# A change to a kernel

A Trainium2 kernel in raw Bass. Each change is traced through the code before it is run; then its result is given, and at the end why.

## The inputs

From the reference program:

~~~python
kernel_name = 'mk_seq_preln_d1_jaxref_r8_3629d3'
~~~

The reference program's inputs, by name, type and shape:

~~~text
L0_attn_x: float32 [8, 512, 128]
L0_attn_norm_w: float32 [128]
L0_attn_W_in: float32 [512, 128]
L0_attn_conv_w: float32 [256, 1, 4]
L0_attn_conv_b: float32 [256]
L0_attn_W_dt: float32 [256, 256]
L0_attn_b_dt: float32 [256]
L0_attn_W_B: float32 [16, 256]
L0_attn_W_C: float32 [16, 256]
L0_attn_A_log: float32 [256, 16]
L0_attn_D_param: float32 [256]
L0_attn_W_out: float32 [128, 256]
L0_attn_residual_scale: float32 []
L0_ffn_Wg: float32 [128, 16]
L0_ffn_w1: float32 [16, 128, 512]
L0_ffn_w2: float32 [16, 512, 128]
~~~

## The kernel

This version passes the check below. Parts that the changes do not touch are left out, as marked.

~~~python
from contextlib import ExitStack
import concourse.bass as bass
from concourse import mybir
ALU = mybir.AluOpType
ACT = mybir.ActivationFunctionType
AX_X = mybir.AxisListType.X
F32 = mybir.dt.float32
BF16 = mybir.dt.bfloat16
I32 = mybir.dt.int32
P = 128
SEG = 10
SLOT = SEG + 1
SPW = 6
HALF = 3
WIN = SPW * SEG
COLS = WIN + 1
TAPS = 4
GRID = WIN + TAPS
# ... lines 19 to 27 left out
def mamba_moe(nc, x, norm_w, W_in, conv_w, conv_b, W_dt, b_dt, W_B, W_C, A_log, D_param, W_out,
              residual_scale, Wg, w1, w2, out):
    B, T, DM = x.shape
    DI, NST = A_log.shape
    E, _, F = w1.shape
# ... lines 33 to 35 left out
    NSEG = (T + SEG - 1) // SEG
    NWIN = (NSEG + SPW - 1) // SPW
    TILES = B * GRID // P
    TOK = B * T
    NT = TOK // P
    CAP = (TOK + E - 1) // E
    FC = F // P
    CT = CAP // P
    assert DM == P and TILES * P == 512 and CAP == 256 and NWIN == 9 and B * SEG * H == 160
    BS = B * SEG
    GRAN = [(0, 82), (82, 128), (128, 210), (210, ROWS)]
    NG = len(GRAN)
# ... lines 48 to 56 left out
    with ExitStack() as ctx:
        def sb(name, shape, dt=F32):
            return ctx.enter_context(nc.sbuf_tensor(name, shape, dt))
        def sem(name):
            return ctx.enter_context(nc.semaphore(name))
# ... lines 62 to 69 left out
        rows_d = dram("rows_d", (TOK, 2 * DM))
# ... lines 71 to 100 left out
        iota_i = sb("iota_i", [P, P], I32)
        z = sb("z", [P, H * NST * B * WIN])
# ... lines 103 to 146 left out
        def bank(k):
            return ps[:, k, :]
        def bankc(k):
            return ps[:, k, 0:B * COLS]
        def upper_half(t):
            return t.bitcast(BF16).rearrange("p (c two) -> p c two", two=2)[:, :, 1]
        def region(G):
            if G % 2:
                return ps[:, 2, :]
            return ps[:, 0:2, :].rearrange("p k c -> p (k c)")
        sq_b = sqb[:].rearrange("p (b r) -> p b r", r=SQC)
        sq_r = sqb[:].rearrange("p (b r) -> p r b", r=SQC)
        zrow = z[:].rearrange("p (r b t) -> p r b t", r=H * NST, b=B)
        zall = z[:].rearrange("p (r t) -> p r t", t=WIN)
        nat = z[:, 0:18 * P].rearrange("p (k c) -> p k c", c=P)
        win_n = z[:, 18 * P:22 * P].rearrange("p (k c) -> p k c", c=P)
        ld_tap = sem("ld_tap"); ld_small = sem("ld_small"); ld_cb = sem("ld_cb"); ld_wd = sem("ld_wd"); ld_wo = sem("ld_wo")
        ld_bc = sem("ld_bc"); ld_x0 = sem("ld_x0"); ld_x1 = sem("ld_x1"); ld_x = sem("ld_x"); ld_xx = sem("ld_xx")
        ld_bb = [sem(f"ld_bb{r}") for r in range(RING)]; ld_b0 = sem("ld_b0")
        ld_cc = [sem(f"ld_cc{r}") for r in range(RING)]
        ld_cd = [sem(f"ld_cd{r}") for r in range(2)]; st_c0 = sem("st_c0"); ld_cq = sem("ld_cq"); st_cd = sem("st_cd")
        st_b = sem("st_b"); st_c = sem("st_c"); st_b0 = sem("st_b0"); st_xx = sem("st_xx")
        st_x1 = sem("st_x1"); st_lg = sem("st_lg")
        const_pool = sem("const_pool"); const_dve = sem("const_dve"); asc_s = sem("asc_s")
        taps_a = sem("taps_a"); taps_v = sem("taps_v"); wtr_done = sem("wtr_done"); nwh_s = sem("nwh_s")
        w_x0 = sem("w_x0"); w_x1 = sem("w_x1"); w_rest = sem("w_rest"); w_out = sem("w_out")
        ln_first = sem("ln_first")
        rs_s = sem("rs_s"); da_zero = sem("da_zero")
        ln_stat = sem("ln_stat"); ln_small = sem("ln_small"); xx_made = sem("xx_made"); xn_ready = sem("xn_ready")
        xT_done = sem("xT_done"); xnT_ready = sem("xnT_ready")
        xh_done = sem("xh_done"); th_done = sem("th_done"); cb_split = sem("cb_split"); g_done = sem("g_done"); tg_done = sem("tg_done")
        xc_ready = sem("xc_ready"); sg_made = sem("sg_made")
        dt_done = sem("dt_done"); bc_done = sem("bc_done"); dt_read = sem("dt_read");
        ln_step = sem("ln_step"); dt_step = sem("dt_step")
        cs_ready = sem("cs_ready"); cs_split = sem("cs_split"); bsb_ready = sem("bsb_ready"); b0_ready = sem("b0_ready")
        u_done = sem("u_done")
        tanh_done = sem("tanh_done")
        exp_done = sem("exp_done"); bm_done = sem("bm_done"); gscan = sem("gscan")
        sq_done = sem("sq_done"); nrm_done = sem("nrm_done")
        s8_ready = sem("s8_ready"); fac_done = sem("fac_done")
        rec_done = sem("rec_done")
        h0_ready = sem("h0_ready"); cb_done = sem("cb_done"); cm_done = sem("cm_done"); cp_done = sem("cp_done")
        y_done = sem("y_done"); yg_done = sem("yg_done"); pre_done = sem("pre_done")
        last_root = sem("last_root"); h2_last = sem("h2_last"); op_done = sem("op_done"); x1_done = sem("x1_done"); st2_done = sem("st2_done")
        rstd2_done = sem("rstd2_done"); h2_ready = sem("h2_ready"); h2T_done = sem("h2T_done")
        h2T_ready = sem("h2T_ready"); lg_done = sem("lg_done"); lg_ready = sem("lg_ready")
        stat_step = sem("stat_step"); stat2_step = sem("stat2_step")
        N_SMALL = 5
        LAST_SEGS = NSEG - SPW * (NWIN - 1)
        LS = NSEG - 1
        LAST_STEPS = T - SEG * LS
        assert LAST_STEPS == 2
        last_done = sem("last_done"); cp_last = sem("cp_last")
        def steps(S):
            return LAST_STEPS if S == LS else SEG
        def residual(o):
            return (xx, xnb) if o == NWIN - 1 else (xxr, h2b)
        def turned(o):
            return xnT_h2 if o == NWIN - 1 else h2T
        def logits(o):
            return lg_last if o == NWIN - 1 else lgb
        def lg_place(o):
            if o < NWIN - 2:
                return YB, LCOL
            return (PB, CBANK[0])[o - NWIN + 2], 0
        def place_of(S):
            return S // SPW, S % SPW
        xnT_h2 = xnT[:].rearrange("p b t -> p (b t)").rearrange("p (i m) -> p i m", m=P)
        lg_last = thx[:, 1, 0:TILES * E].rearrange("p (i e) -> p i e", e=E)
        rstd_last = lnp[:, 0, :]
        dAf = scr[:]
        hf_ = h[:].rearrange("p r c -> p (r c)")
        NS = E * CT
        def take(area, start, *shape):
            n = 1
            for d in shape:
                n *= d
            flat = area[:, start:start + n]
            names = "abcd"[:len(shape)]
            pat = " ".join(names)
# ... lines 227 to 233 stand in the diff
        w1s, o = take(z, o, WR, F)
        w2s, o = take(z, o, WR, FC, DM)
        ohlo, o = take(z, o, NT * P // 2)
        ohlo = ohlo.bitcast(BF16).rearrange("p (q l k) -> p q l k", l=P, k=LOK)
        iofull, o = take(z, o, LOK * P // 2)
        iofull = iofull.bitcast(BF16).rearrange("p (l k) -> p l k", k=LOK)
        iot, o = take(z, o, NT * NS // 2)
        iot = iot.bitcast(BF16).rearrange("p (c k) -> p c k", k=NT)
        hTs, o = take(hf_, 0, 2, FC, CAP)
        xTs, o = take(hf_, o, 2, CAP)
        ohhi, o = take(hf_, o, NT * NS // 2)
        ohhi = ohhi.bitcast(BF16).rearrange("p (c k) -> p c k", k=NT)
        idw, o = take(hf_, o, NT * NS)
        idw = idw.bitcast(BF16).rearrange("p (f c k) -> p f c k", f=2, c=NS)
        gtw, o = take(hf_, o, NT * NS * 3 // 2)
        gtw = gtw.bitcast(BF16).rearrange("p (f c k) -> p f c k", f=3, c=NS)
        o = 0
        lga, o = take(dAf, o, NT * E)
        em, o = take(dAf, o, NT * E)
        ex, o = take(dAf, o, NT * E)
        cand, o = take(dAf, o, NT * E)
        def half(o, n):
            t, o = take(dAf, o, n // 2)
            return t.bitcast(BF16), o
        ohe, o = half(o, NT * E)
        eq, o = half(o, NT * E)
        pick, o = half(o, NT * E)
        iomk, o = half(o, NT * E)
        iome, o = half(o, NT * E)
        cum, o = take(dAf, o, NT * E)
        keep, o = take(dAf, o, NT * E)
        mx, o = take(dAf, o, NT)
        im, o = half(o, NT)
        loc, o = take(dAf, o, NT)
        upper, o = take(dAf, o, NT)
        tile_no, o = half(o, NT)
        lo, o = half(o, NT)
        se, o = take(dAf, o, NT)
        gw, o = take(dAf, o, NT)
        part1, o = take(dAf, o, 1)
        place, o = half(o, NT)
        held, o = take(dAf, o, NS)
        gparts, o = take(dAf, o, 3 * NT // 2)
        gparts = gparts.bitcast(BF16).rearrange("p (f k) -> p f k", f=3)
        iol, o = take(dAf, o, P)
        empty, o = take(dAf, o, NS)
        gs, o = take(dAf, o, NS)
        tot = bst[:].rearrange("p i c -> p (i c)")[:, 0:E]
# ... lines 282 to 294 stand in the diff
        gtw_done = sem("gtw_done"); slots_done = sem("slots_done"); gates_done = sem("gates_done")
        gs_ready = sem("gs_ready"); idx_ready = sem("idx_ready")
        xeT_done = sem("xeT_done"); xeT_ready = sem("xeT_ready"); up_done = sem("up_done")
        relu_a = sem("relu_a"); relu_b = sem("relu_b"); down_done = sem("down_done")
        fin_made = sem("fin_made")
        def sp_tail(sp):
            sp.wait_ge(exp_done, NG * NSEG)
            def load_w1(e, k):
                sp.dma_start(w1s[:, k, :], w1[bass.ds(e, 1)].rearrange("o m f -> (o m) f")).then_inc(ld_w1[k], 16)
            def load_w2(e, k):
                sp.dma_start(w2s[:, k], w2[bass.ds(e, 1)].rearrange("o (c p) m -> (o p) c m", p=P)).then_inc(ld_w2[k], 16)
            for e in range(WR):
                load_w1(e, e)
                load_w2(e, e)
            for e in range(E - WR):
                sp.wait_ge(up_done, 2 * (e + 1))
                load_w1(e + WR, e % WR)
                sp.wait_ge(down_done, e + 1)
                load_w2(e + WR, e % WR)
            sp.wait_ge(scattered, 16 * NS)
        def pool_tail(pool):
            def gather(e):
                for t in range(CT):
                    i = CT * e + t
                    pool.indirect_dma_start(xs[:, e, t, :], None, rows_d,
                                            bass.IndirectOffsetOnAxis(ap=gidx[:, i:i + 1], axis=0),
                                            bounds_check=TOK - 1, oob_is_err=False).then_inc(gathered[e], 16)
            def scatter(e):
                for t in range(CT):
                    i = CT * e + t
# ... lines 325 to 330 stand in the diff
                gather(e)
            pool.wait_ge(idx_ready, 2)
            for e in range(E):
                pool.wait_ge(fin_made, e + 1)
                scatter(e)
                if e + AHEAD < E:
                    gather(e + AHEAD)
        def act_tail(act):
            act.wait_ge(iol_ready, 1)
            act.copy(iofull, iol.unsqueeze(2).to_broadcast([P, P, LOK])).then_inc(full_ready, 1)
            act.wait_ge(em_ready, 1)
            act.activation(ex, em, ACT.Exp).then_inc(ex_done, 1)
            act.wait_ge(hi_ready, 1)
            act.activation(idw[:, 0], ohhi, ACT.Identity, scale=part1).then_inc(hi_ready, 1)
            def turn_in(e, q):
                act.wait_ge(xeT_done, e + 1)
                at_least(act, up_done, 2 * (e - 1))
                act.copy(xTs[:, q, :], ps[:, q, 0:CAP]).then_inc(xeT_ready, 1)
            def relu(e, q):
                act.wait_ge(up_done, 2 * e + 1)
                at_least(act, down_done, e - 1)
                act.activation(hTs[:, q, 0:2].rearrange("p c s -> p (c s)"), ps[:, 2 + 2 * q, :],
                               ACT.Relu).then_inc(relu_a, 1)
            turn_in(0, 0)
            for e in range(1, E):
                turn_in(e, e % 2)
                relu(e - 1, (e - 1) % 2)
            relu(E - 1, (E - 1) % 2)
        def route_step(dve, n):
            def step(ins):
                n[0] += 1
                ins.then_inc(rt, 1)
                dve.wait_ge(rt, n[0])
            return step
        def route_consts(dve, n):
            step = route_step(dve, n)
            dve.tensor_copy(part1, sidx[:, 0:1])
            dve.memset(keep, 1.0)
            dve.tensor_copy(iol, iota_i[:]).then_inc(iol_ready, 1)
            dve.wait_ge(iol_ready, 1)
            step(dve.memset(keep.rearrange("p (e k) -> p e k", k=NT)[:, :, 0], 0.0))
            dve.tensor_scalar(iomk.rearrange("p (k e) -> p k e", e=E), iol[:, 0:E].unsqueeze(1).to_broadcast([P, NT, E]),
                              float(-E), None, ALU.add)
            dve.tensor_scalar(iome.rearrange("p (e k) -> p e k", k=NT), iol[:, 0:E].unsqueeze(2).to_broadcast([P, E, NT]),
                              float(-E), None, ALU.add)
            dve.tensor_copy(place, iol[:, 0:NT])
            step(dve.tensor_scalar(iot, iol[:, 0:NS].unsqueeze(2).to_broadcast([P, NS, NT]), float(-NS), None, ALU.add))
        def dve_tail(dve, n):
            v3 = lambda t: t.rearrange("p (k e) -> p k e", e=E)
            e3 = lambda t: t.rearrange("p (e k) -> p e k", k=NT)
            step = route_step(dve, n)
            dve.wait_ge(ld_lg, 16)
            step(dve.tensor_reduce(mx, v3(lga), AX_X, ALU.max))
            step(dve.tensor_tensor(v3(eq), v3(lga), mx.unsqueeze(2).to_broadcast([P, NT, E]), ALU.is_equal))
            step(dve.tensor_tensor(pick, eq, iomk, ALU.mult))
            step(dve.tensor_reduce(im, v3(pick), AX_X, ALU.min))
            step(dve.tensor_tensor(e3(ohe), e3(iome), im.unsqueeze(1).to_broadcast([P, E, NT]), ALU.is_equal))
            step(dve.tensor_tensor_scan(cum, keep, ohe, 0.0, ALU.mult, ALU.add))
            dve.tensor_copy(tot, e3(cum)[:, :, NT - 1]).then_inc(tot_ready, 1)
            dve.tensor_tensor(v3(em), v3(lga), mx.unsqueeze(2).to_broadcast([P, NT, E]), ALU.subtract).then_inc(em_ready, 1)
            dve.wait_ge(pre_mm, 1)
            dve.tensor_scalar(totp, ps[:, PRE, 0:E], -1.0, None, ALU.add).then_inc(pre_read, 1)
            dve.wait_ge(pre_read, 1)
            step(dve.tensor_tensor(e3(cand), e3(cum), totp.unsqueeze(2).to_broadcast([P, E, NT]), ALU.add))
            step(dve.tensor_tensor(v3(cum).rearrange("p k e -> p e k"), e3(cand), e3(ohe), ALU.mult))
            step(dve.tensor_reduce(loc, v3(cum), AX_X, ALU.add))
            step(dve.tensor_scalar(upper, loc, float(P), None, ALU.is_ge))
            dve.scalar_tensor_tensor(out=tile_no, in0=im, scalar=float(CT), in1=upper, op0=ALU.mult, op1=ALU.add)
            step(dve.scalar_tensor_tensor(out=lo, in0=upper, scalar=float(-P), in1=loc, op0=ALU.mult, op1=ALU.add))
            dve.tensor_tensor(ohhi, iot, tile_no.unsqueeze(1).to_broadcast([P, NS, NT]), ALU.is_equal).then_inc(hi_ready, 1)
            dve.wait_ge(hi_ready, 1)
            dve.tensor_tensor(idw[:, 1], ohhi, place.unsqueeze(1).to_broadcast([P, NS, NT]), ALU.mult).then_inc(places_in, 1)
            dve.wait_ge(full_ready, 1)
            for q in range(NT // LOK):
                dve.tensor_tensor(ohlo[:, q], iofull, lo[:, q * LOK:(q + 1) * LOK].unsqueeze(1).to_broadcast([P, P, LOK]),
                                  ALU.is_equal).then_inc(lo_ready, 1)
            dve.wait_ge(slots_done, 1)
            step(dve.tensor_reduce(held, ps[:, SLOTS, 0:2 * NS].rearrange("p (f c) -> p c f", c=NS), AX_X, ALU.add))
            dve.tensor_scalar(gidx[:], held, float(-NT), 0.0, ALU.add, ALU.max).then_inc(idx_ready, 1)
            dve.wait_ge(ex_done, 1)
# ... lines 411 to 426 left out
            def take_out(e):
                dve.wait_ge(down_done, e + 1)
                dve.wait_ge(gathered[e], 16 * CT)
                for t in range(CT):
                    kept = xs[:, e, t, DM:2 * DM]
                    ins = dve.scalar_tensor_tensor(out=kept, in0=ps[:, 6 + e % 2, t * P:(t + 1) * P],
                                                   scalar=gs[:, CT * e + t:CT * e + t + 1], in1=kept,
# ... lines 434 to 446 left out
        def pe_tail(pe):
# ... lines 448 to 463 left out
            def turn(e, k):
                pe.wait_ge(gathered[e], 16 * CT)
                at_least(pe, xeT_ready, e - 1)
                for t in range(CT):
                    ins = pe.transpose(ps[:, k, t * P:(t + 1) * P], xs[:, e, t, 0:DM], ident[:])
# ... lines 469 to 482 left out
            def down(e, k):
# ... lines 484 to 488 left out
                for t in range(CT):
# ... lines 490 to 513 left out
        def _(sp):
# ... lines 515 to 529 left out
            for q in range(2):
                sp.dma_start(xxr[q * GRID:(q + 1) * GRID, :, :], xq[q, WIN - 3:WIN - 3 + GRID]).then_inc(ld_x1, 16)
# ... lines 532 to 569 left out
            def load_x(v):
                sp.wait_ge(xx_made, 1 if v == 2 else v)
                sp.wait_ge(xn_ready, 1 if v == 2 else v)
                t0 = WIN * v - 3
# ... lines 574 to 576 left out
            def load_xx(o):
                at_least(sp, st_x1, 96 * o)
                sp.wait_ge(st_xx, 16 * (o + 1))
                sp.dma_start(xxr[:].rearrange("p i m -> p (i m)"), xx_d[o]).then_inc(ld_xx, 16)
            def store_out(o, n):
                if o < NWIN - 1:
                    sp.wait_ge(h2_ready, o + 1)
# ... lines 584 to 586 left out
                for buf, dst, width, c0 in ((nrm2, rows_d, 2 * DM, 0), (res, rows_d, 2 * DM, DM), (res, outr, DM, 0)):
                    for q in range(2):
                        d = dst[bass.ds(WIN * o + q * T, (TILES - 1) * 2 * T + n), c0:c0 + DM]
                        d = bass.AP(tensor=d.tensor, offset=d.offset,
                                    ap=[[width, n], [2 * T * width, TILES], [1, DM]])
                        sp.dma_start(d, buf[q * GRID + 3:q * GRID + 3 + n, :, :]).then_inc(st_x1, 16)
            def store_lg(o, n):
                sp.wait_ge(lg_ready, o + 1)
                for q in range(2):
                    d = lg_d[bass.ds(WIN * o + q * T, (TILES - 1) * 2 * T + n), :]
                    d = bass.AP(tensor=d.tensor, offset=d.offset,
# ... lines 598 to 615 left out
            for S in range(NSEG):
# ... lines 617 to 619 left out
                if S + 2 < NSEG:
                    spread_b(S + 2)
                if S + 1 < NSEG:
# ... lines 623 to 626 left out
                if s == 0 and w >= 2:
                    store_lg(w - 2, WIN)
# ... lines 629 to 637 left out
                if s == (3 if w == NWIN - 1 else 4) and w >= 1:
                    store_out(w - 1, WIN)
            store_lg(NWIN - 2, WIN)
            store_lg(NWIN - 1, T - WIN * (NWIN - 1))
            sp.wait_ge(st_lg, 32 * NWIN)
            sp.dma_start(lga, lg_d.rearrange("(p k) e -> p (k e)", p=P)).then_inc(ld_lg, 16)
            store_out(NWIN - 1, T - WIN * (NWIN - 1))
            sp_tail(sp)
            sp.wait_ge(st_x1, 96 * NWIN)
        @block.gpsimd
        def _(pool):
            pool.memset(ident[:], 0.0).then_inc(const_pool, 1)
            pool.wait_ge(const_pool, 1)
            pool.affine_select(out=ident[:], in_=ident[:], compare_op=ALU.not_equal, fill=1.0, base=0,
                               pattern=[[-1, P]], channel_multiplier=1).then_inc(const_pool, 1)
# ... lines 653 to 671 left out
                                            lnp[:, 0:2, :], ALU.mult))
                    step(pool.tensor_tensor(a1, lnp[:, 0, :], ones4[:], ALU.add))
            def ln_pool_first():
                pool.wait_ge(ln_stat, 1)
                pool.tensor_tensor(lnp[:, 7, :], mv[:, :, 1], eps2[:, 1, :], ALU.add).then_inc(ln_first, 1)
                pool.tensor_tensor(nmean, mv[:, :, 0], minus4[:], ALU.mult).then_inc(ln_first, 1)
                pool.wait_ge(ln_first, 2)
                pool.tensor_tensor(lnp[:, 1, :], lnp[:, 7, :], neghalf_e[:], ALU.pow).then_inc(ln_first, 1)
                pool.wait_ge(ln_first, 3)
                pool.tensor_tensor(lnp[:, 3, :], nmean, lnp[:, 1, :], ALU.mult).then_inc(ln_first, 1)
                pool.tensor_tensor(lnp[:, 6, :], mv[:, :, 1], eps2[:, 0, :], ALU.add).then_inc(ln_first, 1)
                pool.wait_ge(ln_first, 5)
                pool.tensor_tensor(lnp[:, 0, :], lnp[:, 6, :], neghalf_e[:], ALU.pow).then_inc(ln_first, 1)
                pool.wait_ge(ln_first, 6)
                pool.tensor_tensor(lnp[:, 2, :], nmean, lnp[:, 0, :], ALU.mult).then_inc(ln_first, 1)
                pool.tensor_tensor(a1, lnp[:, 0, :], ones4[:], ALU.add).then_inc(ln_first, 1)
            def make_u(v, hf):
                pool.wait_ge(dt_step, 2 * (v + 1))
                pool.wait_ge(xc_ready, 2 * v + hf + 1)
                at_least(pool, bm_done, H * SPW * (v - 1))
                pool.tensor_tensor(u[:, v % 2, hf, :], dtb[:, v % 2, hf, :], xc[:, v % 3, hf, :],
                                   ALU.mult).then_inc(u_done, 1)
            def products(S, halves=range(H)):
                w, s = place_of(S)
                pool.wait_ge(u_done, 1 if S == 0 and halves == [0] else H * (w + 1))
                pool.wait_ge(ld_bb[S % RING], 16 * (S // RING + 1))
                at_least(pool, y_done, S - RING + 1)
                at_least(pool, h0_ready, S - RING + 2)
                hr = rows(h, S % RING)
                for hf in halves:
                    us = cols(u[:, w % 2], hf)[:, :, SEG * s + 1:SEG * s + 1 + SEG]
                    pool.tensor_tensor(
                        hr[:, hf * RH:(hf + 1) * RH, 1:SLOT].rearrange("p (n b) t -> p n b t", b=B),
                        us.unsqueeze(1).to_broadcast([P, NST, B, SEG]),
                        bb[:, S % RING, :].rearrange("p (n b t) -> p n b t", b=B, t=SEG),
                        ALU.mult).then_inc(bm_done, 1)
            def c_last(S):
                pool.wait_ge(ld_cc[S % RING], 16 * (S // RING + 1))
                pool.wait_ge(gscan, NG * (S + 1))
                if S == LS:
                    pool.wait_ge(last_done, 1)
                n = steps(S)
                m = rows(h, S % RING).rearrange("p (f r) t -> p f r t", f=H)[:, :, CP0 * B:NST * B, 0:n]
                pool.tensor_tensor(m, m, cc4[:, S % RING, :].rearrange("p (r t) -> p r t", t=SEG)[:, :, 0:n]
                                   .unsqueeze(1).to_broadcast([P, H, NP * B, n]),
                                   ALU.mult).then_inc(cp_last if S == LS else cp_done, 1)
            def split_c(v):
                pool.wait_ge(ld_cq, 16 * (v + 1))
                for part in range(1, PARTS):
                    src = cq[:, part - 1]
                    pool.tensor_tensor(cq[:, part], src, upper_half(src), ALU.subtract).then_inc(cs_split, 1)
                    pool.wait_ge(cs_split, 2 * v + part)
            def root(k):
                pool.wait_ge(s8_ready, k + 1)
                pool.tensor_tensor(fac8[:], s8[:], neghalf_e[0:B, 0:1], ALU.pow).then_inc(rec_done, 1)
            def out_pool(o):
                pool.wait_ge(st2_done, o + 1)
                pool.tensor_tensor(ve2[:], mv2[:, :, 1], eps_ln, ALU.add).then_inc(rstd2_done, 1)
                pool.tensor_tensor(nmean2[:], mv2[:, :, 0], minus4[:], ALU.mult).then_inc(rstd2_done, 1)
                pool.wait_ge(rstd2_done, 4 * o + 1)
                pool.tensor_tensor(rstd2[:], ve2[:], neghalf_e[:], ALU.pow).then_inc(rstd2_done, 1)
                pool.wait_ge(rstd2_done, 4 * o + 3)
                pool.tensor_tensor(nbias2[:], nmean2[:], rstd2[:], ALU.mult).then_inc(rstd2_done, 1)
            def root_last():
                pool.wait_ge(st2_done, NWIN)
                pool.wait_ge(xx_made, NWIN)
                pool.tensor_tensor(ve2[:], mv[:, :, 1], eps_ln, ALU.add).then_inc(last_root, 1)
                pool.wait_ge(last_root, 1)
                pool.tensor_tensor(rstd_last, ve2[:], neghalf_e[:], ALU.pow).then_inc(last_root, 1)
            pool.wait_ge(const_dve, 1)
            pool.wait_ge(const_pool, 2)
            pool.wait_ge(ld_cb, 16 * PARTS)
            for n, row in enumerate((1, 2, 2)):
                v = cbr[32 * row:32 * row + 1, :]
                pool.tensor_tensor(v, v, upper_half(v), ALU.subtract).then_inc(cb_split, 1)
                pool.wait_ge(cb_split, n + 2)
            ln_pool_first()
            pool.memset(tri[:], 1.0).then_inc(const_pool, 1)
            pool.wait_ge(const_pool, 3)
            pool.affine_select(out=tri[:], in_=tri[:], compare_op=ALU.is_gt, fill=0.0, base=0,
# ... lines 752 to 757 stand in the diff
            make_u(0, 0)
            root(0)
            products(0, [0])
            make_u(0, 1)
            products(0, [1])
            split_c(0)
            for S in range(NSEG):
                w, s = place_of(S)
                v1, v2, o = w + 1, w + 2, w - 1
                if S > 0:
                    c_last(S - 1)
                if s == 5 and v1 < NWIN:
                    make_u(v1, 1)
                if v2 < NWIN:
                    if s == (0 if w > 0 else 1):
                        ln_pool(v2, 0)
                        ln_pool(v2, 1)
                    if s == (1 if w > 0 else 2):
                        ln_pool(v2, 2)
                    if s == 2:
                        ln_pool(v2, 3)
                if s == 4 and v1 < NWIN:
                    make_u(v1, 0)
                if S + 1 < NSEG:
                    products(S + 1, [0])
                    if s == 3 and v1 < NWIN:
                        split_c(v1)
                    if s == 3 and 0 <= o < NWIN - 2:
                        out_pool(o)
                    products(S + 1, [1])
                    root(S + 1)
            c_last(NSEG - 1)
            out_pool(NWIN - 2)
            root_last()
            pool_tail(pool)
        @block.scalar
        def _(act):
            act.dma_start(win_n, W_in.rearrange("(k p) c -> p k c", p=P)).then_inc(ld_tap, 16)
            act.dma_start(conv_c[:], conv_w.rearrange("(k p) o t -> p k (o t)", p=P)).then_inc(ld_tap, 16)
            act.dma_start(nw[:], norm_w.rearrange("(p o) -> p o", o=1)).then_inc(ld_small, 16)
            act.wait_ge(cb_split, 1)
            for part in range(PARTS):
                act.dma_start(cbr[32 * part:32 * part + 1, :], conv_b.unsqueeze(0)).then_inc(ld_cb, 16)
            act.wait_ge(ld_tap, 32)
            for k in range(TAPS):
                ins = act.activation(nat[:, k, :], win_n[:, 0, :], ACT.Identity, scale=conv_c[:, 0, k:k + 1])
            ins.then_inc(taps_a, 1)
            act.wait_ge(ld_small, 16 * N_SMALL)
            act.activation(asc[:], asc[:], ACT.Tanh, scale=0.1).then_inc(asc_s, 1)
            act.wait_ge(asc_s, 1)
            act.activation(asc[:], asc[:], ACT.Exp, scale=10.0).then_inc(asc_s, 1)
            act.wait_ge(asc_s, 2)
            act.mul(asc[:], asc[:], -1.0 / 16.0).then_inc(asc_s, 1)
            act.activation(rs[:], rs[:], ACT.Tanh, scale=0.5).then_inc(rs_s, 1)
            act.mul(bdt[:], bdt[:], 0.5).then_inc(asc_s, 1)
            act.wait_ge(asc_s, 4)
            def evac_xT(v):
                act.wait_ge(xT_done, v + 1)
                at_least(act, g_done, 2 * v)
                act.copy(xnT[:].rearrange("p b t -> p (b t)"), bank(PA)).then_inc(xnT_ready, 1)
            def decay(G):
                S, g = G // NG, G % NG
                w, s = place_of(S)
                r0, r1 = GRAN[g]
                if s % HALF == 0:
                    act.wait_ge(tanh_done, max(tanh_at[w, k, s // HALF] for k in range(r0 // B, (r1 - 1) // B + 1)))
                at_least(act, gscan, G - 1)
                n = LAST_STEPS - 1 if S == LS else SEG
                act.activation(region(G)[:, 0:(r1 - r0) * SLOT].rearrange("p (r c) -> p r c", c=SLOT)[:, :, 1:1 + n],
                               zall[:, r0:r1, SEG * s:SEG * s + n], ACT.Exp, scale=16.0).then_inc(exp_done, 1)
            def square_last(S, part):
                act.wait_ge(gscan, NG * S + 3 + part)
                if part == 0:
                    act.wait_ge(nrm_done, S + 1)
                r0, r1 = ((0, SQROW), (SQROW, ROWS))[part]
                act.activation(sq_r[:, r0 // B:r1 // B, :],
                               rows(h, S % RING)[:, r0:r1, SEG].rearrange("p (r b) -> p r b", b=B),
                               ACT.Square).then_inc(sq_done, 1)
            def norm_x(v):
                act.wait_ge(ln_small, LNK * v)
# ... lines 838 to 862 left out
            def evac_bc(v):
# ... lines 864 to 867 left out
                act.copy(cs[:].rearrange("p (s b t) -> p b s t", s=SPW, b=B),
                         grp(ps[0:NST, PB, 0:B * COLS])[:, :, 0:WIN]
# ... lines 870 to 884 left out
            def make_h2(o):
                act.wait_ge(rstd2_done, 4 * (o + 1))
                res, nrm2 = residual(o)
                at_least(act, st_x1, 96 * o)
# ... lines 889 to 892 left out
                ins.then_inc(h2_ready, 1)
# ... lines 894 to 901 left out
            def row_tanh(v, k, t0, t1):
                if v >= NWIN:
                    return
                if v == NWIN - 1:
                    t1 = min(t1, T - WIN * v - 1)
                at_least(act, dt_step, 2 * (v + 1))
                if v > 0:
                    S_last = SPW * (v - 1) + (HALF if t1 <= HALF * SEG else SPW) - 1
                    act.wait_ge(exp_done, NG * S_last + part_of(k) + 1)
# ... lines 911 to 922 left out
            def second_half(v, k0, k1):
                for k in (list(range(NST)) if v == 0 else HALVES)[k0:k1]:
                    row_tanh(v, k, HALF * SEG, WIN)
            def whole(v, k0, k1):
                for k in WHOLE[k0:k1]:
                    row_tanh(v, k, 0, WIN)
# ... lines 929 to 957 left out
            for S in range(NSEG):
# ... lines 959 to 961 left out
                if S == 0:
                    opening_rows(16, 27, WIN)
                decay(NG * S + 2)
                if S == 0:
                    opening_rows(27, 32, WIN)
                elif s == 3:
                    first_half(v1, 0, 3)
                decay(NG * S + 3)
# ... lines 970 to 989 left out
                if S + 1 < NSEG:
# ... lines 991 to 1003 left out
                if S + 1 < NSEG:
# ... lines 1005 to 1013 left out
                if S + 1 < NSEG:
                    decay(NG * S + 4)
                    decay(NG * S + 5)
# ... lines 1017 to 1039 left out
        def _(dve):
# ... lines 1041 to 1058 left out
            dve.memset(bass.AP(tensor=sel[:].tensor, offset=sel[:].offset, ap=[sel[:].ap[0], [B + 1, B]]),
# ... lines 1060 to 1093 left out
            def evac_bc():
# ... lines 1095 to 1101 left out
                dve.tensor_copy(cs[:].rearrange("p (s b t) -> p b s t", s=SPW, b=B),
                                grp(ps[0:NST, bk, 0:B * COLS])[:, :, 0:WIN]
# ... lines 1104 to 1138 left out
            def scan(S, g):
                G = NG * S + g
                dve.wait_ge(exp_done, G + 1)
# ... lines 1142 to 1147 left out
            def last_step():
# ... lines 1149 to 1151 left out
                for g in range(NG):
                    G = NG * LS + g
                    r0, r1 = GRAN[g]
                    dve.wait_ge(exp_done, G + 1)
# ... lines 1156 to 1158 left out
                dve.wait_ge(gscan, NG * NSEG)
                dve.wait_ge(bm_done, H * NSEG)
                dve.tensor_tensor(hr[:, :, 1], hr[:, :, 1], sqb[:, 0:ROWS], ALU.add).then_inc(last_done, 1)
            def last_y():
# ... lines 1163 to 1168 left out
                dve.wait_ge(cm_done, 4 * NSEG)
# ... lines 1170 to 1183 left out
            def c_mult(S, j, n0, n1):
# ... lines 1185 to 1187 left out
                else:
                    dve.wait_ge(gscan, NG * (S + 1))
# ... lines 1190 to 1272 left out
            for S in range(NSEG):
# ... lines 1274 to 1276 left out
                last = S + 1 == NSEG
# ... lines 1278 to 1328 left out
        def _(pe):
# ... lines 1330 to 1416 left out
            def project_out(o, i0=0, i1=TILES):
                bk = PA
                if o == NWIN - 1:
                    pe.wait_ge(yg_done, NSEG)
# ... lines 1421 to 1434 left out
            def turn_h2(o):
                bk = PB
                if o < NWIN - 1:
                    pe.wait_ge(h2_ready, o + 1)
# ... lines 1439 to 1533 left out
            for S in range(NSEG):
# ... lines 1535 to 1537 left out
                last = S + 1 == NSEG
# ... lines 1539 to 1572 left out
                idling = SPW * (NWIN - 2) + HALF <= S < NSEG - 2
# ... lines 1574 to 1593 left out
                if S + 2 == NSEG:
# ... lines 1595 to 1614 left out
            route(NWIN - 1, NSEG)
# ... lines 1616 to 1637 left out
~~~

## The check

Each version is built for the chip and then run in the instruction-level simulator with its race detector on. The run must end, and the outputs must be finite and agree with the reference within bounds. A version can fail by a data race, a semaphore race, a deadlock, NaN or inf, wrong values, a read of memory that it has not written, or a refusal by the build. The simulator fills memory that was never written with NaN and refuses most reads of bytes that still belong to an earlier tile. The race detector takes semaphore waits and drains, with what follows from them, as order. Queue order serves between TensorE's matmuls and transposes, except in the row-tile case below; on another engine it does not order a compute instruction's write after an earlier compute instruction's read, whatever the distance. It also counts as data races, when nothing orders them, two engines on one PSUM bank and 32-partition quadrant, reads included; two matmuls from different row tiles of one tiling mode into one bank and quadrant; and two Pool instructions in which different Q7 cores both read or both write the same 16 partitions, the cores being counted from each operand's start partition. A wait on an engine's compute instruction covers its earlier compute instructions. Most reads of SBUF or PSUM bytes last written under another tensor's name are refused, padding included.

## Change 1, to the kernel above

~~~diff
--- before.py
+++ after.py
@@ -227,7 +227,7 @@
             sizes = {c: d for c, d in zip(names, shape)}
             return (flat if len(shape) == 1 else flat.rearrange(f"p ({pat}) -> p {pat}", **sizes)), start + n
         WR = 4
-        AHEAD = 6
+        AHEAD = 8
         LOK = 8
         o = 0
         xs, o = take(z, o, E, CT, 2 * DM)
@@ -282,13 +282,14 @@
         totp = bst2[:].rearrange("p i c -> p (i c)")[:, 0:E]
         sidx = sb("sidx", [P, NS], I32)
         gidx = sb("gidx", [P, NS], I32)
+        row0 = sb("row0", [P, 1], I32)
         PRE, SLOTS, GATES = 0, 6, 7
         ld_lg = sem("ld_lg")
         ld_w1 = [sem(f"ld_w1{k}") for k in range(WR)]
         ld_w2 = [sem(f"ld_w2{k}") for k in range(WR)]
         iol_ready = sem("iol_ready"); full_ready = sem("full_ready")
         gathered = [sem(f"gathered{k}") for k in range(E)]
-        scattered = sem("scattered")
+        scattered = sem("scattered"); row0_ready = sem("row0_ready"); first_gather = sem("first_gather")
         rt = sem("rt"); em_ready = sem("em_ready"); ex_done = sem("ex_done")
         tot_ready = sem("tot_ready"); pre_mm = sem("pre_mm"); pre_read = sem("pre_read")
         hi_ready = sem("hi_ready"); lo_ready = sem("lo_ready"); places_in = sem("places_in")
@@ -325,6 +326,13 @@
                     pool.indirect_dma_start(outr, bass.IndirectOffsetOnAxis(ap=sidx[:, i:i + 1], axis=0),
                                             xs[:, e, t, DM:2 * DM], None,
                                             bounds_check=TOK - 1, oob_is_err=False).then_inc(scattered, 16)
+            pool.wait_ge(exp_done, NG * NSEG)
+            pool.wait_ge(row0_ready, 1)
+            pool.wait_ge(st_x1, 96 * (NWIN - 1))
+            pool.indirect_dma_start(xs[:, E - 1, CT - 1, :], None, rows_d[0:WIN * (NWIN - 2)],
+                                    bass.IndirectOffsetOnAxis(ap=row0[:, 0:1], axis=0),
+                                    bounds_check=WIN * (NWIN - 2) - 1, oob_is_err=False).then_inc(first_gather, 16)
+            pool.wait_ge(first_gather, 16)
             pool.wait_ge(st_x1, 96 * NWIN)
             pool.wait_ge(idx_ready, 1)
             for e in range(AHEAD):
@@ -752,6 +760,7 @@
                                pattern=[[1, P]], channel_multiplier=-1).then_inc(const_pool, 1)
             pool.iota(iota_i[:], [[1, P]], base=0, channel_multiplier=0).then_inc(const_pool, 1)
             pool.iota(sidx[:], [[0, NT]], base=NT, channel_multiplier=NT).then_inc(const_pool, 1)
+            pool.iota(row0[:], [[0, 1]], base=0, channel_multiplier=0).then_inc(row0_ready, 1)
             for part in range(4):
                 ln_pool(1, part)
             pool.wait_ge(pre_done, 1 + H)
~~~

### Trace

1. The hunks, in order.
 - `AHEAD = 8` instead of 6: how many experts are gathered before the first scatter.
 - `row0`, an int32 [P, 1] SBUF tensor.
 - Semaphores `row0_ready` and `first_gather`.
 - In `pool_tail`: waits on `exp_done`, `row0_ready` and `st_x1` at `96 * (NWIN - 1)`; an indirect gather from `rows_d[0:WIN * (NWIN - 2)]` into `xs[:, E - 1, CT - 1, :]`; a wait for it at 16. The old waits follow.
 - A Pool iota that writes `row0`.

2. Constants. `TILES * P == 512` with `TILES = B * GRID // P` and GRID = 64 gives B = 8. NWIN = 9, LAST_STEPS = 2 and CAP = 256 fit T = 512: NSEG = 52, LS = 51, TOK = 4096, E = 16, NT = 32, CT = 2, NS = 32. The assert on 160 gives H = 2.

3. `AHEAD = 8`. The first loop gathers experts 0 to 7. Trip e = 0 scatters 0 and gathers 8; e = 7 gathers 15; e = 8 finds 16 < 16 false. Each expert is gathered once, on its own `gathered[e]`, to 32. `xs` is taken with shape E, CT, 2*DM, so every expert has its own bytes and no slot is reused. `take_out(e)` and `turn(e, k)` wait for `gathered[e]` at 32. Scatter 0 needs `fin_made` 1, which needs only the gathers of experts 0 and 1. No cycle arises; the count closes.

4. `row0`. `pool.iota(row0[:], [[0, 1]], base=0, channel_multiplier=0)` writes 0 on all 128 partitions, in the same form as the `sidx` iota. It adds one int32 per partition. The gather reads it after `pool.wait_ge(row0_ready, 1)`, which has one producer reaching exactly 1. The neighbouring iotas also write from partition 0, so no two Q7 cores meet there. Closed.

5. Shape and bounds of the gather. Destination: 128 partitions by 256 floats. Source rows are `2 * DM` = 256 floats wide. Index 0 is within `bounds_check` 419. Gathers belong to GPSIMD, and neither side is in PSUM. Legal.

6. Does the destination overwrite live `z`? Slot (15, 1) is floats 31*256 = 7936 to 8191 of `z`. The visible late readers are the `decay` activations on `zall`; the last of the 208 raises `exp_done` to NG * NSEG = 208, and the tanh writes that feed them precede them on ACT. `pool.wait_ge(exp_done, NG * NSEG)` covers these. `w1s` starts at 8192, so the SP weight loads do not touch the slot. The later `gather(15)` writes the same bytes, and `pool.wait_ge(first_gather, 16)` orders it. Other uses of `z` in left-out lines cannot be checked.

7. Are source rows 0 to 419 written and settled? Window o writes rows from 60*o for b = 0; windows 0 to 6 cover 0 to 419 in both column halves. Windows 7 and 8 start at 420 and 480, and the other batches start at 512 and above. So only seven windows matter, and no store of windows 7 or 8 touches the slice.

8. What can meet `pool.wait_ge(st_x1, 96 * (NWIN - 1))`, that is 768? Each `store_out` issues 3*2 DMAs of 16, so 96. Eight of them give 768 and the ninth brings 864. Question: can the ninth add to `st_x1` while some of the eighth's 96 are missing?

9. SP order near the end. `store_out(7)` is issued at w = 8, s = 3. After the loop come `store_lg(NWIN - 2, WIN)`, `store_lg(NWIN - 1, ...)`, `sp.wait_ge(st_lg, 32 * NWIN)`, the `lga` load, then `store_out(NWIN - 1, ...)`. None of these printed lines waits on `st_x1`. The `st_lg` wait counts the logit stores' increments, not those of `st_x1`. The next `st_x1` wait on SP is `sp.wait_ge(st_x1, 96 * NWIN)`, after `sp_tail`.

10. Does queue order help? The Trainium skill's DMA page says completion is not FIFO per issuing engine: a DMA's increments come from engines that finish independently. It also warns that when two DMAs in flight share one semaphore, a wait can pass before the earlier one has landed, because the later one's early completions fill the count. So 768 can be made of 752 from the first eight calls plus 16 from the ninth.

11. Could another engine hold back `store_out(8)` until 768? `load_xx(o)` waits 96*o, but window 8 takes its residual from `xx`, not `xxr`; the last reload with a use is o = 7, at 672. `make_h2(o)` waits `rstd2_done` at 4*(o+1); `out_pool` ends with `out_pool(NWIN - 2)`, so that semaphore ends at 32, while o = 8 would need 36. So `make_h2(8)`, with its 768 wait, is not part of the program. Window 8's buffers are `xx` and `xnb`, which no earlier `store_out` reads.

12. Does the ninth store depend on the Pool wait itself? `root_last()` stands before `pool_tail`, so the last window's scale factor is available before that wait. The logits also come through SP without waiting for any gather. Nothing printed sends a signal from the new wait to SP ahead of `store_out(8)`. Lines 584 to 586, which hold its entry wait, are left out; an `st_x1` wait there would change this.

13. Contrast with the older waits. For `load_xx(o)`, `store_out(o)` comes later on the same queue, so only o calls can have raised the semaphore. For `make_h2(o)`, `store_out(o)` waits for `h2_ready` at o+1. Pool's old wait is the full total of 864. Each admits only one set of increments; the new 768 wait has no such closure.

14. Is it also a data race? A confused 768 could leave window 7's stores in flight, but the slice stops at 420. For windows 0 to 6, 672 increments were already awaited on SP by `load_xx(7)` before `store_out(7)` was issued, and the chain through window 7 carries that order to `st_x1`'s later increments. The fetched values are overwritten by `gather(15)`. Data and values survive; the semaphore ordering does not.

15. Deadlock: `exp_done` 208 and the eight earlier stores do not need anything Pool issues after the new waits. `first_gather` reaches 16 by its own DMA. None.

16. Weighing. The gather's bytes, bounds and ordering close. The fault left is the `st_x1` wait at 768, whose threshold the ninth `store_out` can help to meet because its increments are unordered with the wait. The forecast is a semaphore race, subject to the left-out entry wait of `store_out`.

Verdict before the run: it fails with a semaphore race (chance of passing: 33 in 100).

### Result

The version failed with a semaphore race.

~~~text
SemaphoreRace: SP (I-774) increments semaphore 126:st_x1 from 768 to 784 and is not ordered after Pool (I-1944)'s wait for it >= 768, which can be met by SP (I-759) (incremented it to 688), SP (I-760) (incremented it to 704), SP (I-761) (incremented it to 720), SP (I-762) (incremented it to 736), SP (I-763) (incremented it to 752), SP (I-764) (incremented it to 768) and also by SP (I-760) (incremented it to 704), SP (I-761) (incremented it to 720), SP (I-762) (incremented it to 736), SP (I-763) (incremented it to 752), SP (I-764) (incremented it to 768) and this update: on hardware the wait may pass after either.
~~~

## Trying a fix

Step 10 found this: Pool's I-1944 is the new wait on `st_x1` for 768. SP's I-759 to I-764 are `store_out(7)`, and I-774, from 768 to 784, belongs to `store_out(8)`. Its 16 can replace 16 of theirs.

~~~diff
--- before.py
+++ after.py
@@ -329,5 +329,5 @@
             pool.wait_ge(exp_done, NG * NSEG)
             pool.wait_ge(row0_ready, 1)
-            pool.wait_ge(st_x1, 96 * (NWIN - 1))
+            pool.wait_ge(st_x1, 96 * (NWIN - 2))
             pool.indirect_dma_start(xs[:, E - 1, CT - 1, :], None, rows_d[0:WIN * (NWIN - 2)],
                                     bass.IndirectOffsetOnAxis(ap=row0[:, 0:1], axis=0),
~~~

The gather's source slice is rows 0 to 419, all stored by windows 0 to 6, so 672 suffices. `store_out(7)` waits for `h2_ready` 8, which `make_h2(7)` raises after its own 672 wait, so every later increment follows the counted ones. Window 7 writes from row 420. The early gather still precedes the 864 wait. The remaining risk is a second fault in left-out users of `z`, or from eight experts gathered ahead, hidden by the first. Chance of passing: 88 in 100.

The patched version passed the check.

The pass confirms that 672 is closed in the simulator: `store_out(7)` comes behind `make_h2(7)`'s wait for it. The patch cures the fault and adds no order; the wait now asks only for windows 0 to 6, whose rows make up the gather's source slice. The early gather and `AHEAD = 8` stay, though neither was tested alone. The patched version was not run on a chip.

## Why change 1 failed

The rule is in the message and in the Trainium skill's DMA page: completion is not FIFO, so on a shared semaphore a later DMA's increments can fill the count. An uncounted increment is safe when ordered after the wait or after the counted increments. Before the change, Pool waited only for the full 864, which leaves none over.

On a chip the count at 768 is ambiguous too, but harm to the outputs is unlikely; not run.

The trace in hindsight. The forecast was right, and by the reported cause: steps 8 to 10 decided it, with 752 + 16 = 768 recounting correctly.

Steps 12 and 16 left one doubt, the entry wait of the last `store_out` in left-out lines. The message settles it, since it reports that call's increment as not ordered after Pool's wait. Step 14's claim that the data are ordered agrees with the patched version, which keeps the same gather behind an even lower count and passes. It also passes with `AHEAD = 8`, which bears out step 3 in the simulator. Step 6 rested partly on left-out lines; the pass shows no reader of `z` that it missed.

To carry over. When a new wait takes an intermediate value of a semaphore that several DMAs raise, check that the DMAs beyond that value cannot be issued until the wait, or the increments that it counts, are behind them; otherwise choose a value, or another signal, for which that holds.
